# A change to a kernel

A Trainium2 kernel in Tile. Each change is traced through the code before it is run; then its result is given, and at the end why.

## The inputs

From the reference program:

~~~python
kernel_name = 'mk_adj_resnorm_d2_adj_256_4a4ca0'
~~~

The reference program's inputs, by name, type and shape:

~~~text
x: float32 [64, 256, 256]
adj: float32 [64, 256, 256]
L0_gnn_W: float32 [256, 256]
L0_gnn_b: float32 [256]
L0_gnn_alpha: float32 [1]
L1_gnn_w_se: float32 [3, 256]
L1_gnn_b_se: float32 [3]
L1_gnn_conv1_w: float32 [256, 256, 1]
L1_gnn_bn1_g: float32 [256]
L1_gnn_bn1_b: float32 [256]
L1_gnn_bn1_m: float32 [256]
L1_gnn_bn1_v: float32 [256]
L1_gnn_conv2_w: float32 [256, 256, 17]
L1_gnn_bn2_g: float32 [256]
L1_gnn_bn2_b: float32 [256]
L1_gnn_bn2_m: float32 [256]
L1_gnn_bn2_v: float32 [256]
L1_gnn_w_msg: float32 [256, 256]
L1_gnn_b_msg: float32 [256]
L1_gnn_w_ih: float32 [768, 512]
L1_gnn_b_ih: float32 [768]
L1_gnn_w_hh: float32 [768, 256]
L1_gnn_b_hh: float32 [768]
~~~

## The kernel

This version passes the check below.

~~~python
import math
from contextlib import ExitStack
import concourse.bass as bass
import concourse.tile as tile
from concourse import mybir
from concourse.masks import make_identity
from concourse._compat import with_exitstack
F32 = mybir.dt.float32
AF = mybir.ActivationFunctionType
ALU = mybir.AluOpType
AX = mybir.AxisListType
P = 128
LN_EPS = 1e-5
BN_EPS = 1e-5
MIN_ALPHA = 1e-10
def bcast_rows(v, n, rows=P):
    return bass.AP(tensor=v.tensor, offset=v.offset, ap=[[0, rows], [1, n]])
@with_exitstack
def kernel_body(
    ctx: ExitStack,
    tc: tile.TileContext,
    x: bass.AP,
    adj: bass.AP,
    w0T: bass.AP,
    b0: bass.AP,
    alpha: bass.AP,
    w_seT: bass.AP,
    b_se: bass.AP,
    conv1T: bass.AP,
    bn1_g: bass.AP,
    bn1_b: bass.AP,
    bn1_m: bass.AP,
    bn1_v: bass.AP,
    conv2T: bass.AP,
    bn2_g: bass.AP,
    bn2_b: bass.AP,
    bn2_m: bass.AP,
    bn2_v: bass.AP,
    w_msgT: bass.AP,
    b_msg: bass.AP,
    w_ihT: bass.AP,
    b_ih: bass.AP,
    w_hhT: bass.AP,
    b_hh: bass.AP,
    out: bass.AP,
):
    nc = tc.nc
    B, N, D = x.shape
    TAPS = conv2T.shape[1]
    PAD = TAPS // 2
    NSE = w_seT.shape[1]
    NCH = N // P
    DCH = D // P
    FL, NT = 48, 32
    GT = N // NT
    Q = P // GT
    NQ = B // Q
    assert N == 256 and D == 256 and B % Q == 0 and TAPS == FL - NT + 1 and FL == 3 * NT // 2
    const = ctx.enter_context(tc.tile_pool(name="const", bufs=1))
    dram = ctx.enter_context(tc.tile_pool(name="dram", bufs=1, space=bass.MemoryType.DRAM))
    ps = ctx.enter_context(tc.tile_pool(name="ps", bufs=4, space=bass.MemoryType.PSUM))
    psacc = ctx.enter_context(tc.tile_pool(name="psacc", bufs=4, space=bass.MemoryType.PSUM))
    loads = ctx.enter_context(tc.tile_pool(name="loads", bufs=2))
    work = ctx.enter_context(tc.tile_pool(name="work", bufs=2))
    freq = ctx.enter_context(tc.tile_pool(name="freq", bufs=1))
    small = ctx.enter_context(tc.tile_pool(name="small", bufs=4))
    def bank(name):
        return ps.tile([P, 512], F32, tag="bank", name=name)
    def accbank(name):
        return psacc.tile([P, 512], F32, tag="acc", name=name)
    xin, ain = {}, {}
    def load(g):
        if g >= B:
            return
        ain[g] = loads.tile([P, NCH, N], F32, name="adj_t")
        nc.sync.dma_start(ain[g], adj[g].rearrange("(c p) m -> p c m", p=P))
        xin[g] = loads.tile([P, NCH, D], F32, name="x_t")
        nc.sync.dma_start(xin[g], x[g].rearrange("(c p) f -> p c f", p=P))
    w0 = const.tile([P, DCH, D], F32)
    b0_t = const.tile([P, D], F32)
    wc1 = const.tile([P, DCH, D + NSE], F32)
    bc1 = const.tile([P, D + NSE], F32)
    wmsg = const.tile([P, DCH, D], F32)
    bmsg_t = const.tile([P, D], F32)
    alpha_t = const.tile([P, 1], F32)
    load(0)
    nc.sync.dma_start(alpha_t, bcast_rows(alpha, 1))
    load(1)
    nc.scalar.dma_start(w0, w0T.rearrange("(k p) o -> p k o", p=P))
    nc.scalar.dma_start(b0_t, bcast_rows(b0, D))
    nc.scalar.dma_start(wc1[:, :, :D], conv1T.rearrange("(k p) o -> p k o", p=P))
    nc.scalar.dma_start(wc1[:, :, D:], w_seT.rearrange("(k p) o -> p k o", p=P))
    nc.scalar.dma_start(wmsg, w_msgT.rearrange("(k p) o -> p k o", p=P))
    ident = const.tile([P, P], F32)
    make_identity(nc, ident)
    neg_half = const.tile([P, 4], F32)
    nc.vector.memset(neg_half, -0.5)
    nc.vector.tensor_scalar(alpha_t, alpha_t, MIN_ALPHA, None, op0=ALU.max)
    scols = const.tile([P, NCH, P], F32, name="scols")
    nc.gpsimd.memset(scols, 0.0)
    for c in (NSE, 32 + NSE):
        nc.gpsimd.memset(scols[:, :, c : c + 1], 1.0)
    HALF = 3 * DCH // 2
    wrz = const.tile([P, 7, HALF, D], F32)
    B11, B21, B22, T1, T2, T3, T4 = range(7)
    wn = const.tile([P, 3 * DCH, D], F32)
    brz_t = const.tile([P, 2, D], F32)
    bn_t = const.tile([P, 2, D], F32)
    bn2_bias = const.tile([P, DCH], F32)
    def batch_norms(pool):
        vectors = pool.tile([16, P], F32, name="bn_in")
        for i, a in enumerate((bn1_g, bn2_g, bn1_b, bn2_b, bn1_m, bn2_m, bn1_v, bn2_v)):
            nc.sync.dma_start(vectors[2 * i : 2 * i + 2], a.rearrange("(c p) -> c p", p=P))
        scale = pool.tile([P, D], F32, name="scale")
        yield
        p = bank("p_bn")
        nc.tensor.transpose(p[:, :16], vectors, ident[:16, :16])
        cols = pool.tile([P, 4, 4], F32, name="bn")
        nc.vector.tensor_copy(cols.rearrange("p i n -> p (i n)"), p[:, :16])
        g, b, m, v = (cols[:, i, :] for i in range(4))
        nc.vector.tensor_scalar(v, v, BN_EPS, None, op0=ALU.add)
        nc.gpsimd.tensor_tensor(v, v, neg_half, op=ALU.pow)
        nc.vector.tensor_mul(g, g, v)
        nc.vector.tensor_mul(m, m, g)
        nc.vector.tensor_sub(b, b, m)
        nc.vector.tensor_copy(bn2_bias, b[:, 2:4])
        ones = pool.tile([P, P], F32, name="ones")
        nc.vector.memset(ones, 1.0)
        rows = [bank("p_norm") for _ in range(2)]
        for i, col in enumerate((g[:, 0:1], g[:, 1:2], b[:, 0:1], b[:, 1:2], g[:, 2:3], g[:, 3:4])):
            diagonal = pool.tile([P, P], F32, name="diagonal", bufs=2)
            nc.vector.tensor_scalar(diagonal, ident, col, None, op0=ALU.mult)
            nc.tensor.matmul(rows[i // 4][:, i % 4 * P : (i % 4 + 1) * P], ones, diagonal, start=True, stop=True)
        nc.scalar.activation(scale, rows[1][:, :D], AF.Copy, scale=2.0 / FL)
        nc.vector.tensor_mul(
            wc1[:, :, :D], wc1[:, :, :D], rows[0][:, :D].unsqueeze(1).to_broadcast([P, DCH, D])
        )
        nc.vector.tensor_copy(bc1[:, :D], rows[0][:, D:])
        yield scale
    FREQ = tuple(3 * k for k in (-4, 2, -6, 1, 5, -7, -3)) + tuple(3 * k + 1 for k in (*range(8), *range(-8, 0)))
    NF = len(FREQ)
    RE = (1, 4, 6, 8, 9, 10, 11) + tuple(range(16, 32))
    IM = (3, 5, 7, 12, 13, 14, 15) + tuple(range(32, 48))
    NU = NF + 1
    GC = 5
    GW = 52
    NPARTS = 13
    KT = GC * TAPS
    TR = 16
    fm_rows = 2 * P + NT
    fm0 = P - PAD
    fm = dram.tile([fm_rows, FL], F32, name="fm")
    ud = [dram.tile([NU * GC, GW, D], F32, name=f"ud{i}") for i in range(3)]
    fwd = const.tile([P, GT // 2 + 2, FL], F32)
    DFT_W = {}
    def tables(pool):
        period = pool.tile([1, 25 * FL], F32, name="period")
        for k in range(FL):
            nc.vector.memset(period[:, k::FL], math.cos(2 * math.pi * k / FL))
        def wave(f, sine, n):
            first = 0 if not sine else (3 * FL // 4 if f > 0 else FL // 4)
            return period[:, first : first + abs(f) * (n - 1) + 1 : abs(f)]
        fwd_row = pool.tile([1, FL, FL], F32, name="fwd_row")
        w_row = pool.tile([1, TAPS, 2, NU], F32, name="w_row")
        zeros = pool.tile([NT, FL * fm_rows // NT], F32, name="zeros")
        nc.gpsimd.memset(zeros, 0.0)
        nc.gpsimd.dma_start(fm.rearrange("(p r) f -> p (r f)", p=NT), zeros)
        for r in range(2):
            nc.vector.memset(w_row[:, :, r, NF], (0.5, 1.0)[r])
        nc.vector.memset(w_row[:, 1::2, 1, NF], 0.0)
        for n, f in enumerate(FREQ):
            nc.vector.tensor_copy(w_row[:, :, 0, n], wave(f, False, TAPS))
            nc.vector.tensor_copy(w_row[:, :, 1, n], wave(f, True, TAPS))
        wd = dram.tile([TAPS, 2 * NU], F32, name="wd")
        nc.sync.dma_start(wd.unsqueeze(0), w_row.rearrange("p t h n -> p t (h n)"))
        wt = pool.tile([KT, 2 * NU], F32, name="wt")
        for c in range(GC):
            nc.sync.dma_start(wt[c * TR : (c + 1) * TR], wd[:TR])
        nc.sync.dma_start(wt[GC * TR :], bcast_rows(wd[TR], 2 * NU, GC))
        mask = pool.tile([KT, GC], F32, name="mask")
        dft_w = DFT_W[0] = pool.tile([KT, 2, NU, GC], F32, name="dft_w")
        nc.vector.tensor_reduce(
            mask, ident[:KT, : GC * TR].rearrange("p (c t) -> p c t", c=GC), AX.X, ALU.add
        )
        nc.vector.tensor_add(mask, mask, ident[:KT, GC * TR : KT])
        nc.vector.tensor_mul(
            dft_w.rearrange("p h n c -> p (h n) c"), wt.unsqueeze(2).to_broadcast([KT, 2 * NU, GC]),
            mask.unsqueeze(1).to_broadcast([KT, 2 * NU, GC]),
        )
        for r in range(2):
            nc.vector.memset(fwd_row[:, :, 2 * r], 1.0)
        nc.vector.memset(fwd_row[:, 1::2, 2], -1.0)
        for n, f in enumerate(FREQ):
            nc.vector.tensor_copy(fwd_row[:, :, RE[n]], wave(f, False, FL))
            nc.vector.tensor_copy(fwd_row[:, :, IM[n]], wave(-f, True, FL))
        nc.sync.dma_start(fm[fm0 : fm0 + FL].unsqueeze(0), fwd_row)
        for j in range(GT // 2 + 2):
            first = fm0 + PAD - NT * (j - 1)
            nc.sync.dma_start(fwd[:, j, :], fm[first : first + P])
    TAPS_OF = {}
    def load_taps(pool, n):
        if n == NPARTS:
            return
        ng = GW // NPARTS
        tp = TAPS_OF[n] = pool.tile([KT, ng, D], F32, name="taps", bufs=2)
        def taps(c, t, count, step):
            channel = min(c * GW + n * ng, D - ng)
            return bass.AP(
                tensor=conv2T.tensor, offset=conv2T.offset + (channel * TAPS + t) * D,
                ap=[[step * D, count], [TAPS * D, ng], [1, D]],
            )
        for c in range(GC):
            nc.sync.dma_start(tp[c * TR : (c + 1) * TR], taps(c, 0, TR, 1))
        nc.sync.dma_start(tp[GC * TR : KT - 1], taps(0, TR, GC - 1, GW * TAPS))
        nc.sync.dma_start(tp[KT - 1 :], taps(GC - 1, TR, 1, 1))
    def weights(pool, n, scale):
        ng = GW // NPARTS
        load_taps(pool, n + 1)
        tp = TAPS_OF.pop(n)
        nc.vector.tensor_mul(tp, tp, scale[:KT].unsqueeze(1).to_broadcast([KT, ng, D]))
        m = NU * GC
        us = [pool.tile([m, ng, D], F32, name=f"u_set{i}", bufs=2) for i in range(4)]
        for i in range(2):
            for j in range(0, ng, 2):
                p = accbank("p_u").rearrange("p (g o) -> p g o", g=2)
                for h in range(2):
                    nc.tensor.matmul(
                        p[:m, h], DFT_W[0][:, i].rearrange("p n c -> p (n c)"), tp[:, j + h], start=True, stop=True
                    )
                nc.scalar.copy(us[i][:, j : j + 2], p[:m])
            if i == 1:
                nc.vector.tensor_sub(us[3], us[1], us[0])
                nc.gpsimd.tensor_tensor(us[2], us[0], us[1], op=ALU.add)
                for d, u in zip(ud, (us[0], us[3], us[2])):
                    nc.gpsimd.dma_start(d[:, n * ng : (n + 1) * ng], u)
            yield
    def layernorm(y, engine, eps=LN_EPS):
        chunks = range(y.shape[1])
        st = small.tile([P, NCH, nc.vector.BN_STATS_DIM], F32, name="ln_st")
        mv = small.tile([P, NCH, nc.vector.BN_AGGR_DIM], F32, name="ln_mv")
        rs = small.tile([P, NCH], F32, name="ln_rs")
        for c in chunks:
            nc.vector.bn_stats(st[:, c, :], y[:, c, :])
            nc.vector.bn_aggr(mv[:, c, :], st[:, c, :])
        nc.vector.tensor_scalar(rs[:, : len(chunks)], mv[:, : len(chunks), 1], eps, None, op0=ALU.add)
        nc.gpsimd.tensor_tensor(rs[:, : len(chunks)], rs[:, : len(chunks)], neg_half[:, : len(chunks)], op=ALU.pow)
        if engine is nc.vector:
            for c in chunks:
                nc.vector.tensor_scalar(
                    y[:, c, :], y[:, c, :], mv[:, c, 0:1], rs[:, c : c + 1], op0=ALU.subtract, op1=ALU.mult
                )
        else:
            mr = small.tile([P, NCH], F32, name="ln_mr")
            nc.vector.scalar_tensor_tensor(mr[:, : len(chunks)], mv[:, : len(chunks), 0], -1.0, rs[:, : len(chunks)], op0=ALU.mult, op1=ALU.mult)
            for c in chunks:
                nc.scalar.activation(
                    y[:, c, :], y[:, c, :], AF.Identity, bias=mr[:, c : c + 1], scale=rs[:, c : c + 1]
                )
    xc_d = [dram.tile([Q, N, D], F32, name=f"xc_d{q}") for q in range(NQ)]
    x1_d = [dram.tile([Q, N, D], F32, name=f"x1_d{q}") for q in range(NQ)]
    xn_d = [dram.tile([P, 2 * DCH, N], F32, name=f"xn_d{g}") for g in range(B)]
    ADJT, DIS, XB, X1, XN, MSG, AT = {}, {}, {}, {}, {}, {}, {}
    def layer0(g):
        a_t, x_t = ain.pop(g), xin.pop(g)
        adjT = work.tile([P, NCH, 3, P], F32, name="adjT", bufs=3)
        ADJT[g] = adjT
        deg = small.tile([P, NCH], F32, name="deg")
        if g < 2:
            nc.vector.tensor_reduce(deg, a_t, AX.X, ALU.add)
        else:
            for c in range(NCH):
                nc.scalar.activation(adjT[:, c, 0:2, :].rearrange("p n q -> p (n q)"), a_t[:, c, :], AF.Copy, accum_out=deg[:, c : c + 1])
        nc.vector.scalar_tensor_tensor(deg, deg, 0.0, deg, op0=ALU.is_equal, op1=ALU.add)
        dis = small.tile([P, NCH], F32, name="dis")
        nc.gpsimd.tensor_tensor(dis, deg, neg_half[:, :NCH], op=ALU.pow)
        adeg = small.tile([P, NCH], F32, name="adeg")
        nc.vector.tensor_scalar(adeg, deg, alpha_t, None, op0=ALU.mult)
        p = bank("p_adjT").rearrange("p (c n) -> p c n", c=NCH)
        for mc in range(NCH):
            for c in range(NCH):
                nc.tensor.transpose(p[:, mc, c * P : (c + 1) * P], a_t[:, c, mc * P : (mc + 1) * P], ident)
        nc.scalar.copy(adjT[:, :, 0:3:2, :], p.rearrange("p c (n q) -> p c n q", q=P))
        for mc in range(NCH):
            nc.vector.scalar_tensor_tensor(
                adjT[:, mc, 1, :], ident, adeg[:, mc : mc + 1], adjT[:, mc, 2 * mc, :],
                op0=ALU.mult, op1=ALU.add,
            )
        x1 = work.tile([P, NCH, D], F32, name="x1")
        X1[g] = x1
        for c in range(NCH):
            nc.scalar.activation(x1[:, c, :], x_t[:, c, :], AF.Copy, scale=dis[:, c : c + 1])
        nc.gpsimd.tensor_tensor(x_t, x_t, b0_t.unsqueeze(1).to_broadcast([P, NCH, D]), op=ALU.add)
        yield
        hT = work.tile([P, DCH, N], F32, name="hT", bufs=1)
        p = bank("p_hT").rearrange("p (k n) -> p k n", k=DCH)
        for k in range(DCH):
            for mc in range(NCH):
                nc.tensor.matmul(
                    p[:, k, :], x1[:, mc, k * P : (k + 1) * P],
                    adjT[:, mc, 1 - mc : 3 - mc, :].rearrange("p n q -> p (n q)"),
                    start=mc == 0, stop=mc == NCH - 1,
                )
        nc.scalar.copy(hT, p)
        yield
        p = bank("p_out0").rearrange("p (c o) -> p c o", c=NCH)
        for c in range(NCH):
            for k in range(DCH):
                nc.tensor.matmul(
                    p[:, c, :], hT[:, k, c * P : (c + 1) * P], w0[:, k, :], start=k == 0, stop=k == DCH - 1
                )
        for c in range(NCH):
            nc.vector.scalar_tensor_tensor(
                x1[:, c, :], p[:, c, :], dis[:, c : c + 1], x_t[:, c, :], op0=ALU.mult, op1=ALU.add
            )
        layernorm(x1, nc.scalar)
        nc.scalar.dma_start(x1_d[g // Q][g % Q].rearrange("(c p) d -> p c d", p=P), x1)
        yield
    def layer1(g, V, place):
        x1, adjT = X1.pop(g), ADJT.pop(g)
        xn = work.tile([P, 2 * DCH, N], F32, name="xn")
        x1T = xn[:, :DCH]
        p = bank("p_x1T").rearrange("p (k n) -> p k n", k=DCH)
        for k in range(DCH):
            for c in range(NCH):
                nc.tensor.transpose(p[:, k, c * P : (c + 1) * P], x1[:, c, k * P : (k + 1) * P], ident)
        nc.scalar.copy(x1T, p)
        yield
        h = work.tile([P, NCH, D + NSE], F32, name="h", bufs=1)
        for c in range(NCH):
            p = bank("p_conv1")[:, : D + NSE]
            for k in range(DCH):
                nc.tensor.matmul(
                    p, x1T[:, k, c * P : (c + 1) * P], wc1[:, k, :], start=k == 0, stop=k == DCH - 1
                )
            nc.vector.tensor_tensor(h[:, c, :], p, bc1, op=ALU.add)
        nc.scalar.activation(h[:, :, :D], h[:, :, :D], AF.Relu)
        s3 = h[:, :, D:]
        cols = scols.rearrange("p c (q r) -> p c q r", r=32)
        nc.vector.tensor_copy(cols[:, :, :, :NSE], s3.unsqueeze(2).to_broadcast([P, NCH, 4, NSE]))
        sq3 = small.tile([P, NCH, NSE], F32, name="sq3")
        nc.vector.scalar_tensor_tensor(sq3, s3, -1.0, s3, op0=ALU.mult, op1=ALU.mult)
        nsq = small.tile([P, NCH], F32, name="nsq")
        nc.vector.tensor_reduce(nsq, sq3, AX.X, ALU.add)
        nc.vector.tensor_scalar(
            cols[:, :, 2:4, NSE], nsq.unsqueeze(2).to_broadcast([P, NCH, 2]), 0.5, None, op0=ALU.mult
        )
        yield
        msg = work.tile([P, NCH, D], F32, name="msg", bufs=1)
        p = bank("p_msg").rearrange("p (c d) -> p c d", c=NCH)
        for c in range(NCH):
            for k in range(DCH):
                nc.tensor.matmul(
                    p[:, c, :], x1T[:, k, c * P : (c + 1) * P], wmsg[:, k, :], start=k == 0, stop=k == DCH - 1
                )
        nc.vector.tensor_tensor(msg, p, bmsg_t.unsqueeze(1).to_broadcast([P, NCH, D]), op=ALU.add)
        nc.scalar.activation(msg, msg, AF.Relu)
        yield
        mid = GT // 2
        for k in range(DCH):
            p = bank("p_dft")
            for c, t0, t1 in ((0, 0, mid + 1), (1, mid - 1, GT)):
                first = t0 + 1 - c * mid
                nc.tensor.matmul(
                    p[:, t0 * FL : t1 * FL], h[:, c, k * P : (k + 1) * P],
                    fwd[:, first : first + t1 - t0, :].rearrange("p t f -> p (t f)"),
                    start=c == 0, stop=True, skip_group_check=c == 1,
                )
            nc.scalar.copy(
                V[:, :, k, place * GT : (place + 1) * GT],
                p[:, : GT * FL].rearrange("p (t f) -> p f t", f=FL),
            )
        yield
        p = bank("p_rows")
        for c in range(NCH):
            nc.tensor.transpose(p[:, c * P : (c + 1) * P], scols[:, c, :], ident)
        dl = work.tile([64, N], F32, name="dist_l", bufs=1)
        nc.scalar.copy(dl, p[0:64, :N])
        dr = work.tile([64, N], F32, name="dist_r", bufs=1)
        nc.vector.tensor_copy(dr, p[64:P, :N])
        yield
        aT = work.tile([P, NCH, 2, P], F32, name="aT", bufs=1)
        for c in range(NCH):
            rows = slice(32 * c, 32 * c + 32)
            p = bank("p_dist")[:, :N]
            nc.tensor.matmul(p, dl[rows, c * P : (c + 1) * P], dr[rows, :], start=True, stop=True)
            nc.scalar.activation(aT[:, c].rearrange("p n q -> p (n q)"), p, AF.Exp, bias=nsq[:, c : c + 1], scale=2.0)
        nc.vector.tensor_mul(aT, aT, adjT[:, :, 0:3:2, :])
        yield
        p = bank("p_nmp").rearrange("p (k n) -> p k n", k=DCH)
        for k in range(DCH):
            for mc in range(NCH):
                nc.tensor.matmul(
                    p[:, k, :], msg[:, mc, k * P : (k + 1) * P], aT[:, mc].rearrange("p n q -> p (n q)"),
                    start=mc == 0, stop=mc == NCH - 1,
                )
        nc.scalar.copy(xn[:, DCH:], p)
        nc.scalar.dma_start(xn_d[g], xn)
        yield
    VM = freq.tile([P, FL, D], F32, name="VM")
    V, M = VM.rearrange("p f (k q) -> p f k q", k=DCH), VM
    def load_u(n, i):
        u = ustream.tile([P, DCH, D], F32, name="u")
        nc.sync.dma_start(
            u, ud[i][n * GC : (n + 1) * GC].rearrange("c g o -> (c g) o")[:D].rearrange("(k p) o -> p k o", p=P)
        )
        return u
    def product(p, j, v, u):
        for k in range(DCH):
            nc.tensor.matmul(p[:, j * D : (j + 1) * D], v[:, k, :], u[:, k, :], start=k == 0, stop=k == DCH - 1)
    def half(p):
        return p.rearrange("p (j o) -> p j o", j=2)
    PAIRS = [(0,), (1, 2), (3, 4), (5, 6)] + [(7 + i, 15 + i) for i in (0, 4, 1, 5, 2, 6, 3, 7)]
    STEPS = len(PAIRS)
    AB = {}
    def of_pair(T, at, step):
        first, last = at[PAIRS[step][0]], at[PAIRS[step][-1]]
        return T[:, first : last + 1 : max(last - first, 1)]
    def sums(step):
        AB[step] = freq.tile([P, 2, DCH, P], F32, name="ab", bufs=2)
        nc.vector.tensor_add(AB[step][:, : len(PAIRS[step])], of_pair(V, RE, step), of_pair(V, IM, step))
    def products(step):
        ab = AB.pop(step)
        if step + 1 < STEPS:
            sums(step + 1)
        if step == 0:
            p = accbank("p_real")
            for r in range(2):
                product(p, r, V[:, 2 * r], load_u(NF, r))
            nc.scalar.copy(M[:, 0:3:2, :], half(p))
            sub2(M[:, 0, :], M[:, 2, :])
            yield
        count = len(PAIRS[step])
        re, im = of_pair(M, RE, step), of_pair(M, IM, step)
        p = {}
        for t, v in ((1, of_pair(V, RE, step)), (0, ab), (2, of_pair(V, IM, step))):
            q = accbank(f"p_k{t}")
            for j, n in enumerate(PAIRS[step]):
                product(q, j, v[:, j], load_u(n, t))
            p[t] = half(q)[:, :count]
            if t == 0:
                nc.scalar.copy(re, p[0])
            elif t == 2:
                nc.vector.tensor_add(im, re, p[1])
                nc.vector.tensor_sub(re, re, p[2])
            yield
    def sub2(lo, hi):
        nc.vector.tensor_sub(hi, lo, hi)
        nc.vector.scalar_tensor_tensor(lo, lo, 2.0, hi, op0=ALU.mult, op1=ALU.subtract)
    def add2(lo, hi):
        nc.vector.tensor_add(hi, lo, hi)
        nc.vector.scalar_tensor_tensor(lo, lo, 2.0, hi, op0=ALU.mult, op1=ALU.subtract)
    def blocks(first, by, count=1):
        return bass.AP(
            tensor=M.tensor, offset=M.offset + first * D, ap=[list(M.ap[0]), [by * D, 2], [1, count * D]]
        )
    def four(re, im):
        by = im - re
        sub2(blocks(re, by, 2), blocks(re + 2, by, 2))
        sub2(blocks(re, by), blocks(re + 1, by))
        add2(M[:, re + 2, :], M[:, im + 3, :])
        sub2(M[:, im + 2, :], M[:, re + 3, :])
    stt = nc.vector.scalar_tensor_tensor
    def real_part(t, x, y, angle):
        c, s = math.cos(angle), math.sin(angle)
        if abs(c) >= abs(s):
            stt(t, y, -s / c, x, op0=ALU.mult, op1=ALU.add)
            return c
        stt(t, x, c / s, y, op0=ALU.mult, op1=ALU.subtract)
        return s
    def imaginary_part(t, x, y, angle):
        c, s = math.cos(angle), math.sin(angle)
        if abs(c) >= abs(s):
            stt(t, x, s / c, y, op0=ALU.mult, op1=ALU.add)
            return c
        stt(t, y, c / s, x, op0=ALU.mult, op1=ALU.add)
        return s
    def turned(re, im, angle):
        t = freq.tile([P, 2, D], F32, name="turn", bufs=3)
        x, y = M[:, re, :], M[:, im, :]
        real_part(t[:, int(re > im), :], x, y, angle)
        return imaginary_part(t[:, int(re < im), :], x, y, angle), t
    ORDER = (0, 2, 1, 3, 4, 6, 5, 7)
    def real_transform():
        sub2(M[:, 0:3:2, :], M[:, 1:4:2, :])
        yield
        sub2(M[:, 4:6, :].rearrange("p a o -> p (a o)"), M[:, 6:8, :].rearrange("p a o -> p (a o)"))
        add2(M[:, 6, :], M[:, 7, :])
        r = math.sqrt(0.5)
        for i, by in enumerate((-1.0, 1.0, -r, r)):
            stt(M[:, 4 + i, :], M[:, 4 + i, :], by, M[:, i, :], op0=ALU.mult, op1=ALU.add)
        stt(M[:, 0:4, :], M[:, 0:4, :], 2.0, M[:, 4:8, :], op0=ALU.mult, op1=ALU.subtract)
        yield
        four(8, 12)
        yield
        nc.vector.tensor_sub(M[:, 8, :], M[:, 0, :], M[:, 8, :])
        nc.vector.tensor_add(M[:, 12, :], M[:, 4, :], M[:, 12, :])
        for i, x, y in ((1, 9, 13), (2, 10, 14), (3, 15, 11)):
            angle = math.pi * ORDER[i] / 8
            t = freq.tile([P, 2, D], F32, name="turn", bufs=3)
            by = real_part(t[:, 0, :], M[:, x, :], M[:, y, :], angle)
            imaginary_part(t[:, 1, :], M[:, x, :], M[:, y, :], angle)
            stt(M[:, 8 + i, :], t[:, 0, :], -by, M[:, i, :], op0=ALU.mult, op1=ALU.add)
            stt(M[:, 12 + i, :], t[:, 1, :], by, M[:, 4 + i, :], op0=ALU.mult, op1=ALU.add)
            yield
        stt(M[:, 0:8, :], M[:, 0:8, :], 2.0, M[:, 8:16, :], op0=ALU.mult, op1=ALU.subtract)
        yield
    CR, CI = 16, 32
    def complex_begin(step):
        i = PAIRS[step][0] - 7
        sub2(blocks(CR + i, 16), blocks(CR + i + 8, 16))
        yield
        if i >= 4:
            i -= 4
            sub2(blocks(CR + i, 16), blocks(CR + i + 4, 16))
            yield
            add2(M[:, CR + 8 + i, :], M[:, CI + 12 + i, :])
            sub2(M[:, CI + 8 + i, :], M[:, CR + 12 + i, :])
            yield
    def four_turned(re, im, angle):
        by, low = abs(re - im), min(re, im)
        z = [blocks(low + i, by) for i in range(4)]
        c2, t2 = turned(re + 2, im + 2, 2 * angle)
        stt(z[2], t2, -c2, z[0], op0=ALU.mult, op1=ALU.add)
        stt(z[0], t2, c2, z[0], op0=ALU.mult, op1=ALU.add)
        yield
        c1, t1 = turned(re + 1, im + 1, angle)
        c3, t3 = turned(re + 3, im + 3, 3 * angle)
        stt(z[3], t3, -c3 / c1, t1, op0=ALU.mult, op1=ALU.add)
        stt(t1, t3, c3 / c1, t1, op0=ALU.mult, op1=ALU.add)
        stt(z[1], t1, -c1, z[0], op0=ALU.mult, op1=ALU.add)
        stt(z[0], t1, c1, z[0], op0=ALU.mult, op1=ALU.add)
        yield
        for lo, hi, by in ((re + 2, im + 3, c1), (im + 2, re + 3, -c1)):
            stt(M[:, hi, :], M[:, hi, :], by, M[:, lo, :], op0=ALU.mult, op1=ALU.add)
            stt(M[:, lo, :], M[:, lo, :], 2.0, M[:, hi, :], op0=ALU.mult, op1=ALU.subtract)
        yield
    def output(q, n, re, im):
        plain = M[:, n // 8 * 8 + ORDER.index(n % 8), :]
        x, y = M[:, re, :], M[:, im, :]
        t = freq.tile([P, 2, D], F32, name="turn", bufs=3)
        by = [real_part(t[:, j, :], x, y, 2 * math.pi * (n + 16 * j) / FL) for j in range(2)]
        low = min(re, im)
        for j in range(2):
            stt(M[:, low + 16 * j, :], t[:, j, :], by[j], plain, op0=ALU.mult, op1=ALU.add)
        nc.sync.dma_start(
            xc_d[q].rearrange("g (t a b) d -> (g t) a b d", a=2, b=16)[:, :, n, :], M[:, low : low + 17 : 16, :]
        )
    def complex_end(q):
        four(CR, CI)
        yield
        for outs in (((0, 0, 0), (8, 1, 0)), ((4, 2, 0), (12, 3, 1))):
            for n, i, exchanged in outs:
                output(q, n, (CR, CI)[exchanged] + i, (CI, CR)[exchanged] + i)
            yield
        add2(M[:, CR + 4 : CR + 6, :], M[:, CI + 6 : CI + 8, :])
        sub2(M[:, CI + 4 : CI + 6, :], M[:, CR + 6 : CR + 8, :])
        yield
        for n, re, im, angle in ((2, CR + 4, CI + 4, math.pi / 4), (6, CI + 6, CR + 6, 3 * math.pi / 4)):
            low = min(re, im)
            c, t = turned(re + 1, im + 1, angle)
            stt(blocks(low + 1, 16), t, -c, blocks(low, 16), op0=ALU.mult, op1=ALU.add)
            stt(blocks(low, 16), t, c, blocks(low, 16), op0=ALU.mult, op1=ALU.add)
            yield
            output(q, n, re, im)
            output(q, n + 8, re + 1, im + 1)
            yield
        for n, re, im, angle in ((1, CR + 8, CI + 8, math.pi / 8), (3, CI + 12, CR + 12, 3 * math.pi / 8)):
            yield from four_turned(re, im, angle)
            output(q, n, re, im)
            output(q, n + 8, re + 1, im + 1)
            yield
            output(q, n + 4, re + 2, im + 2)
            output(q, n + 12, im + 3, re + 3)
            yield
    GATE, CONV, SUMS = {}, {}, {}
    def load_conv(g):
        CONV[g] = gate.tile([P, NCH, D], F32, name="xc_g")
        nc.sync.dma_start(CONV[g], xc_d[g // Q][g % Q].rearrange("(c p) d -> p c d", p=P))
    def load_gate(g):
        x1 = gate.tile([P, NCH, D], F32, name="x1_g")
        nc.sync.dma_start(x1, x1_d[g // Q][g % Q].rearrange("(c p) d -> p c d", p=P))
        inputs = gate.tile([P, 3 * DCH, N], F32, name="inputs")
        nc.sync.dma_start(inputs[:, : 2 * DCH], xn_d[g])
        GATE[g] = x1, inputs
    def residual(g):
        nc.gpsimd.dma_start(
            CONV[g], x1_d[g // Q][g % Q].rearrange("(c p) d -> p c d", p=P), accum_op=ALU.add
        )
    def transposed(g):
        xc = CONV.pop(g)
        xcT = GATE[g][1][:, 2 * DCH :]
        p = bank("p_xcT").rearrange("p (k n) -> p k n", k=DCH)
        for k in range(DCH):
            for c in range(NCH):
                nc.tensor.transpose(p[:, k, c * P : (c + 1) * P], xc[:, c, k * P : (k + 1) * P], ident)
        for k in range(DCH):
            nc.scalar.activation(xcT[:, k], p[:, k], AF.Relu, bias=bn2_bias[:, k : k + 1])
    def halves(inputs):
        return [inputs[:, i * HALF : (i + 1) * HALF, c * P : (c + 1) * P] for c in range(2) for i in range(2)]
    def input_sums(g):
        A11, A12, A21, A22 = halves(GATE[g][1])
        S = SUMS[g] = gate.tile([P, 4, HALF, P], F32, name="sums", bufs=1)
        nc.gpsimd.tensor_tensor(S[:, 2], A11, A21, op=ALU.subtract)
        nc.gpsimd.tensor_tensor(S[:, 0], A21, A22, op=ALU.add)
        nc.gpsimd.tensor_tensor(S[:, 1], S[:, 0], A11, op=ALU.subtract)
        nc.gpsimd.tensor_tensor(S[:, 3], A12, S[:, 1], op=ALU.subtract)
    def gru(g):
        following = g % Q + 1 < Q
        (x1, inputs), S = GATE.pop(g), SUMS.pop(g)
        trz = gate.tile([P, 4, D], F32, name="trz", bufs=1)
        nn = gate.tile([P, NCH, D], F32, name="nn", bufs=1)
        if following:
            load_gate(g + 1)
        A11, A12, A21, A22 = halves(inputs)
        def block(p, j, a, b):
            for k in range(HALF):
                nc.tensor.matmul(
                    p[:, j * D : (j + 1) * D], a[:, k], wrz[:, b, k], start=k == 0, stop=k == HALF - 1
                )
        p15, p26 = accbank("p_rz"), accbank("p_rz")
        block(p15, 0, A11, B11)
        block(p26, 0, A12, B21)
        block(p15, 1, S[:, 0], T1)
        block(p26, 1, S[:, 1], T2)
        yield
        if following:
            residual(g + 1)
        first = gate.tile([P, 2, D], F32, name="first", tag="gn")
        nc.vector.tensor_add(first, half(p15), brz_t)
        nc.vector.tensor_add(trz[:, 0:2], first[:, 0:1].to_broadcast([P, 2, D]), half(p26))
        p7, p34 = accbank("p_rz"), accbank("p_rz")
        block(p7, 0, S[:, 2], T3)
        block(p34, 0, S[:, 3], B22)
        block(p34, 1, A22, T4)
        nc.vector.tensor_add(trz[:, 3], trz[:, 1], p7[:, :D])
        nc.vector.tensor_add(trz[:, 1:3], trz[:, 1:4:2], half(p34))
        nc.scalar.activation(trz[:, 0:4:2], trz[:, 0:4:2], AF.Tanh, scale=0.5)
        nc.vector.tensor_add(trz[:, 1:4:2], trz[:, 1:4:2], first[:, 1:2].to_broadcast([P, 2, D]))
        nc.scalar.activation(trz[:, 1:4:2], trz[:, 1:4:2], AF.Tanh, scale=0.5)
        if following:
            transposed(g + 1)
        yield
        for c in range(NCH):
            terms = [(inputs[:, k, c * P : (c + 1) * P], wn[:, k]) for k in range(3 * DCH)]
            if c == 0 and following:
                input_sums(g + 1)
            if c == 1 and g % Q + 2 < Q:
                load_conv(g + 2)
            p = accbank("p_n")
            for o, part in ((1, terms[:DCH]), (0, terms[DCH:])):
                for j, (lhsT, w) in enumerate(part):
                    nc.tensor.matmul(
                        p[:, o * D : (o + 1) * D], lhsT, w, start=j == 0, stop=j == len(part) - 1
                    )
            gn = gate.tile([P, 2, D], F32, name="gn")
            nc.vector.tensor_add(gn, p.rearrange("p (i d) -> p i d", i=2), bn_t)
            nc.vector.scalar_tensor_tensor(
                gn[:, 1, :], trz[:, 2 * c], 1.0, gn[:, 1, :], op0=ALU.add, op1=ALU.mult
            )
            nc.vector.scalar_tensor_tensor(
                gn[:, 0, :], gn[:, 1, :], 0.5, gn[:, 0, :], op0=ALU.mult, op1=ALU.add
            )
            nc.scalar.activation(nn[:, c, :], gn[:, 0, :], AF.Tanh)
            if g == B - 1:
                part = slice(c, c + 1)
            elif c == NCH - 1:
                part = slice(0, NCH)
            else:
                yield
                continue
            y, t, n = x1[:, part], trz[:, 1:4:2][:, part], nn[:, part]
            nc.vector.scalar_tensor_tensor(y, t, 3.0, y, op0=ALU.add, op1=ALU.mult)
            nc.vector.scalar_tensor_tensor(n, t, 1.0, n, op0=ALU.subtract, op1=ALU.mult)
            nc.vector.tensor_sub(y, y, n)
            layernorm(y, nc.scalar, 4 * LN_EPS)
            nc.scalar.dma_start(out[g].rearrange("(c p) d -> p c d", p=P)[:, part], y)
            yield
    def merge(main, other, every=1):
        for i, _ in enumerate(main):
            yield
            if i % every == every - 1 and next(other, "end") != "end":
                yield
        yield from other
    def chain(*stages):
        for stage in stages:
            yield from stage
    def take(stage, n):
        for _ in range(n):
            if next(stage, "end") == "end":
                return
            yield
    def both(a, b):
        while [s for s in (a, b) if next(s, "end") != "end"]:
            yield
    def run(stage):
        for _ in stage:
            pass
    PLACES = (("other",), ("layer0",), (), (), ("layer0",), ("other", "layer0"), ())
    def graphs(first, part, V, others):
        for i in part:
            load(first + i + 3)
            given = {"layer0": layer0(first + i + 2) if i + 2 < Q else iter(()), "other": others[i]}
            for piece, _ in enumerate(layer1(first + i, V, i)):
                yield
                for name in PLACES[piece]:
                    if next(given[name], "end") != "end":
                        yield
            yield from given["other"]
    with tc.tile_pool(name="setup", bufs=1) as setup:
        norms = batch_norms(setup)
        next(norms)
        load_taps(setup, 0)
        nc.sync.dma_start(bmsg_t, bcast_rows(b_msg, D))
        nc.sync.dma_start(bc1[:, D:], bcast_rows(b_se, NSE))
        run(merge(layer0(0), layer0(1)))
        scale2 = next(norms)
        tables(setup)
        load(2)
        def gate_weights():
            for b, half_inputs, cols in ((B11, 0, 0), (T1, 0, 1), (B21, 1, 0), (B22, 1, 1)):
                at = slice(cols * D, (cols + 1) * D)
                if half_inputs == 0:
                    parts = ((slice(0, DCH), w_hhT), (slice(DCH, HALF), w_ihT[D : D + P]))
                else:
                    parts = ((slice(0, 1), w_ihT[D + P :]), (slice(1, HALF), w_ihT[:D]))
                for k, w in parts:
                    nc.sync.dma_start(wrz[:, b, k], w[:, at].rearrange("(k p) o -> p k o", p=P))
            for k, w in ((0, w_hhT), (DCH, w_ihT[D:]), (2 * DCH, w_ihT[:D])):
                nc.sync.dma_start(wn[:, k : k + DCH], w[:, 2 * D :].rearrange("(k p) o -> p k o", p=P))
            yield
            yield
            for to, a, b in ((T3, B22, T1), (T1, T1, B11), (T2, B22, T1), (T4, B21, T2)):
                nc.vector.tensor_sub(wrz[:, to], wrz[:, a], wrz[:, b])
            yield
        more_weights = gate_weights()
        others = [weights(setup, i, scale2) for i in range(NPARTS)]
        others += [take(more_weights, 1) for i in range(NPARTS, Q)]
        run(graphs(0, range(Q), V, others))
        bih_t = setup.tile([P, 3 * D], F32, name="bih", tag="taps", bufs=2)
        nc.sync.dma_start(bih_t, bcast_rows(b_ih, 3 * D))
        bhh_t = setup.tile([P, 3 * D], F32, name="bhh", tag="taps", bufs=2)
        nc.sync.dma_start(bhh_t, bcast_rows(b_hh, 3 * D))
        brz = brz_t.rearrange("p i d -> p (i d)")
        nc.vector.tensor_add(brz, bih_t[:, : 2 * D], bhh_t[:, : 2 * D])
        nc.vector.tensor_sub(brz_t[:, 1], brz_t[:, 1], brz_t[:, 0])
        nc.vector.tensor_copy(bn_t[:, 0, :], bih_t[:, 2 * D :])
        nc.vector.tensor_copy(bn_t[:, 1, :], bhh_t[:, 2 * D :])
    ustream = ctx.enter_context(tc.tile_pool(name="ustream", bufs=6))
    gate = ctx.enter_context(tc.tile_pool(name="gate", bufs=2))
    ahead = ctx.enter_context(tc.tile_pool(name="ahead", bufs=1))
    AHEAD = 6
    V2 = ahead.tile([P, FL, DCH, AHEAD * GT], F32, name="V2")
    EARLY = 4
    def gates(q, part):
        for i in part:
            if i == 0:
                load_conv(q * Q)
                load_gate(q * Q)
                yield
                load_conv(q * Q + 1)
                residual(q * Q)
                yield
                transposed(q * Q)
                yield
                input_sums(q * Q)
                yield
            yield from gru(q * Q + i)
    def nothing():
        return iter(())
    late = nothing()
    for q in range(NQ):
        first = (q + 1) * Q
        more = q + 1 < NQ
        end = complex_end(q)
        if more:
            if q:
                others = [both(take(late, 3 if i % 3 == 0 else 2), take(end, 2)) for i in range(AHEAD)]
            else:
                others = [nothing() for _ in range(AHEAD)]
            begin = chain(merge(layer0(first), layer0(first + 1)), graphs(first, range(AHEAD), V2, others))
        sums(0)
        real = real_transform()
        for step in range(STEPS):
            if step < 4:
                run(products(step))
            else:
                run(merge(products(step), take(real, 1)))
                run(complex_begin(step))
            if q:
                run(take(late, (0, 1, 1, 1, 1, 1, 2, 1, 2, 1, 2, 1)[step]))
            else:
                run(take(begin, 2 + step // 4))
        run(real)
        if not q:
            run(merge(begin, end, 3))
        elif more:
            run(merge(merge(take(late, 20), take(begin, 6), 3), take(end, 5), 5))
            run(begin)
        else:
            run(merge(late, end, 2))
        if more:
            run(late)
            run(end)
            for f in range(0, FL, 12):
                nc.scalar.copy(V[:, f : f + 12, :, : AHEAD * GT], V2[:, f : f + 12])
            early = gates(q, range(EARLY))
            others = [take(early, 2) for _ in range(Q)]
            run(graphs(first, range(AHEAD, Q), V, others))
            run(early)
            late = gates(q, range(EARLY, Q))
        else:
            run(gates(q, range(Q)))
_OUT = ((64, 256, 256), "float32")
def kernel(**inputs):
    import numpy as _np
    import concourse.bacc as _bacc
    import concourse.tile as _tile
    from concourse import mybir as _mybir
    from concourse.bass_utils import run_bass_kernel_spmd as _run
    i = {k: _np.asarray(v) for k, v in inputs.items()}
    given = {
        "x": i["x"],
        "adj": i["adj"],
        "w0T": i["L0_gnn_W"].T,
        "b0": i["L0_gnn_b"],
        "alpha": i["L0_gnn_alpha"],
        "w_seT": i["L1_gnn_w_se"].T,
        "b_se": i["L1_gnn_b_se"],
        "conv1T": i["L1_gnn_conv1_w"][:, :, 0].T,
        "bn1_g": i["L1_gnn_bn1_g"],
        "bn1_b": i["L1_gnn_bn1_b"],
        "bn1_m": i["L1_gnn_bn1_m"],
        "bn1_v": i["L1_gnn_bn1_v"],
        "conv2T": i["L1_gnn_conv2_w"].transpose(1, 2, 0),
        "bn2_g": i["L1_gnn_bn2_g"],
        "bn2_b": i["L1_gnn_bn2_b"],
        "bn2_m": i["L1_gnn_bn2_m"],
        "bn2_v": i["L1_gnn_bn2_v"],
        "w_msgT": i["L1_gnn_w_msg"].T,
        "b_msg": i["L1_gnn_b_msg"],
        "w_ihT": i["L1_gnn_w_ih"].T,
        "b_ih": i["L1_gnn_b_ih"],
        "w_hhT": i["L1_gnn_w_hh"].T,
        "b_hh": i["L1_gnn_b_hh"],
    }
    nc = _bacc.Bacc("TRN2", target_bir_lowering=False, num_devices=1)
    arrays, args = {}, []
    for name, a in given.items():
        a = _np.ascontiguousarray(a)
        arrays[f"in_{name}_dram"] = a
        args.append(nc.dram_tensor(f"in_{name}_dram", a.shape, _mybir.dt.from_np(a.dtype), kind="ExternalInput").ap())
    shape, dtype = _OUT
    args.append(nc.dram_tensor("out_dram", shape, _mybir.dt.from_np(_np.dtype(dtype)), kind="ExternalOutput").ap())
    with _tile.TileContext(nc) as tc:
        kernel_body(tc, *args)
    r = _run(nc, [arrays], core_ids=[0])
    return r.results[0]["out_dram"]
~~~

## The check

Each version is built for the chip and then run in the instruction-level simulator with its race detector on. The run must end, and the outputs must be finite and agree with the reference within bounds. A version can fail by a data race, a semaphore race, a deadlock, NaN or inf, wrong values, a read of memory that it has not written, or a refusal by the build. The simulator fills memory that was never written with NaN and refuses most reads of bytes that still belong to an earlier tile. Tile gives a tile its slot at its first write; tiles of one tag take their slots in the order in which the code first writes them, while other ready work may be reordered; a deadlock over slots is found when the kernel is built.

## Change 1, to the kernel above

~~~diff
--- before.py
+++ after.py
@@ -68,6 +68,9 @@
         return ps.tile([P, 512], F32, tag="bank", name=name)
     def accbank(name):
         return psacc.tile([P, 512], F32, tag="acc", name=name)
+    marks = []
+    def mark(op):
+        marks.append(op.ins)
     xin, ain = {}, {}
     def load(g):
         if g >= B:
@@ -309,8 +312,10 @@
                     p[:, c, :], hT[:, k, c * P : (c + 1) * P], w0[:, k, :], start=k == 0, stop=k == DCH - 1
                 )
         for c in range(NCH):
-            nc.vector.scalar_tensor_tensor(
-                x1[:, c, :], p[:, c, :], dis[:, c : c + 1], x_t[:, c, :], op0=ALU.mult, op1=ALU.add
+            mark(
+                nc.vector.scalar_tensor_tensor(
+                    x1[:, c, :], p[:, c, :], dis[:, c : c + 1], x_t[:, c, :], op0=ALU.mult, op1=ALU.add
+                )
             )
         layernorm(x1, nc.scalar)
         nc.scalar.dma_start(x1_d[g // Q][g % Q].rearrange("(c p) d -> p c d", p=P), x1)
@@ -332,7 +337,7 @@
                 nc.tensor.matmul(
                     p, x1T[:, k, c * P : (c + 1) * P], wc1[:, k, :], start=k == 0, stop=k == DCH - 1
                 )
-            nc.vector.tensor_tensor(h[:, c, :], p, bc1, op=ALU.add)
+            mark(nc.vector.tensor_tensor(h[:, c, :], p, bc1, op=ALU.add))
         nc.scalar.activation(h[:, :, :D], h[:, :, :D], AF.Relu)
         s3 = h[:, :, D:]
         cols = scols.rearrange("p c (q r) -> p c q r", r=32)
@@ -352,7 +357,7 @@
                 nc.tensor.matmul(
                     p[:, c, :], x1T[:, k, c * P : (c + 1) * P], wmsg[:, k, :], start=k == 0, stop=k == DCH - 1
                 )
-        nc.vector.tensor_tensor(msg, p, bmsg_t.unsqueeze(1).to_broadcast([P, NCH, D]), op=ALU.add)
+        mark(nc.vector.tensor_tensor(msg, p, bmsg_t.unsqueeze(1).to_broadcast([P, NCH, D]), op=ALU.add))
         nc.scalar.activation(msg, msg, AF.Relu)
         yield
         mid = GT // 2
@@ -384,7 +389,7 @@
             p = bank("p_dist")[:, :N]
             nc.tensor.matmul(p, dl[rows, c * P : (c + 1) * P], dr[rows, :], start=True, stop=True)
             nc.scalar.activation(aT[:, c].rearrange("p n q -> p (n q)"), p, AF.Exp, bias=nsq[:, c : c + 1], scale=2.0)
-        nc.vector.tensor_mul(aT, aT, adjT[:, :, 0:3:2, :])
+        mark(nc.vector.tensor_mul(aT, aT, adjT[:, :, 0:3:2, :]))
         yield
         p = bank("p_nmp").rearrange("p (k n) -> p k n", k=DCH)
         for k in range(DCH):
@@ -456,8 +461,11 @@
     def four(re, im):
         by = im - re
         sub2(blocks(re, by, 2), blocks(re + 2, by, 2))
+        yield
         sub2(blocks(re, by), blocks(re + 1, by))
+        yield
         add2(M[:, re + 2, :], M[:, im + 3, :])
+        yield
         sub2(M[:, im + 2, :], M[:, re + 3, :])
     stt = nc.vector.scalar_tensor_tensor
     def real_part(t, x, y, angle):
@@ -490,7 +498,7 @@
             stt(M[:, 4 + i, :], M[:, 4 + i, :], by, M[:, i, :], op0=ALU.mult, op1=ALU.add)
         stt(M[:, 0:4, :], M[:, 0:4, :], 2.0, M[:, 4:8, :], op0=ALU.mult, op1=ALU.subtract)
         yield
-        four(8, 12)
+        run(four(8, 12))
         yield
         nc.vector.tensor_sub(M[:, 8, :], M[:, 0, :], M[:, 8, :])
         nc.vector.tensor_add(M[:, 12, :], M[:, 4, :], M[:, 12, :])
@@ -520,58 +528,61 @@
         by, low = abs(re - im), min(re, im)
         z = [blocks(low + i, by) for i in range(4)]
         c2, t2 = turned(re + 2, im + 2, 2 * angle)
+        yield
         stt(z[2], t2, -c2, z[0], op0=ALU.mult, op1=ALU.add)
         stt(z[0], t2, c2, z[0], op0=ALU.mult, op1=ALU.add)
         yield
         c1, t1 = turned(re + 1, im + 1, angle)
+        yield
         c3, t3 = turned(re + 3, im + 3, 3 * angle)
+        yield
         stt(z[3], t3, -c3 / c1, t1, op0=ALU.mult, op1=ALU.add)
         stt(t1, t3, c3 / c1, t1, op0=ALU.mult, op1=ALU.add)
+        yield
         stt(z[1], t1, -c1, z[0], op0=ALU.mult, op1=ALU.add)
         stt(z[0], t1, c1, z[0], op0=ALU.mult, op1=ALU.add)
         yield
         for lo, hi, by in ((re + 2, im + 3, c1), (im + 2, re + 3, -c1)):
             stt(M[:, hi, :], M[:, hi, :], by, M[:, lo, :], op0=ALU.mult, op1=ALU.add)
             stt(M[:, lo, :], M[:, lo, :], 2.0, M[:, hi, :], op0=ALU.mult, op1=ALU.subtract)
-        yield
+            yield
     def output(q, n, re, im):
         plain = M[:, n // 8 * 8 + ORDER.index(n % 8), :]
         x, y = M[:, re, :], M[:, im, :]
         t = freq.tile([P, 2, D], F32, name="turn", bufs=3)
         by = [real_part(t[:, j, :], x, y, 2 * math.pi * (n + 16 * j) / FL) for j in range(2)]
+        yield
         low = min(re, im)
         for j in range(2):
             stt(M[:, low + 16 * j, :], t[:, j, :], by[j], plain, op0=ALU.mult, op1=ALU.add)
         nc.sync.dma_start(
             xc_d[q].rearrange("g (t a b) d -> (g t) a b d", a=2, b=16)[:, :, n, :], M[:, low : low + 17 : 16, :]
         )
+        yield
     def complex_end(q):
-        four(CR, CI)
-        yield
-        for outs in (((0, 0, 0), (8, 1, 0)), ((4, 2, 0), (12, 3, 1))):
-            for n, i, exchanged in outs:
-                output(q, n, (CR, CI)[exchanged] + i, (CI, CR)[exchanged] + i)
-            yield
+        yield from four(CR, CI)
+        yield
+        for n, i, exchanged in ((0, 0, 0), (8, 1, 0), (4, 2, 0), (12, 3, 1)):
+            yield from output(q, n, (CR, CI)[exchanged] + i, (CI, CR)[exchanged] + i)
         add2(M[:, CR + 4 : CR + 6, :], M[:, CI + 6 : CI + 8, :])
+        yield
         sub2(M[:, CI + 4 : CI + 6, :], M[:, CR + 6 : CR + 8, :])
         yield
         for n, re, im, angle in ((2, CR + 4, CI + 4, math.pi / 4), (6, CI + 6, CR + 6, 3 * math.pi / 4)):
             low = min(re, im)
             c, t = turned(re + 1, im + 1, angle)
+            yield
             stt(blocks(low + 1, 16), t, -c, blocks(low, 16), op0=ALU.mult, op1=ALU.add)
             stt(blocks(low, 16), t, c, blocks(low, 16), op0=ALU.mult, op1=ALU.add)
             yield
-            output(q, n, re, im)
-            output(q, n + 8, re + 1, im + 1)
-            yield
+            yield from output(q, n, re, im)
+            yield from output(q, n + 8, re + 1, im + 1)
         for n, re, im, angle in ((1, CR + 8, CI + 8, math.pi / 8), (3, CI + 12, CR + 12, 3 * math.pi / 8)):
             yield from four_turned(re, im, angle)
-            output(q, n, re, im)
-            output(q, n + 8, re + 1, im + 1)
-            yield
-            output(q, n + 4, re + 2, im + 2)
-            output(q, n + 12, im + 3, re + 3)
-            yield
+            yield from output(q, n, re, im)
+            yield from output(q, n + 8, re + 1, im + 1)
+            yield from output(q, n + 4, re + 2, im + 2)
+            yield from output(q, n + 12, im + 3, re + 3)
     GATE, CONV, SUMS = {}, {}, {}
     def load_conv(g):
         CONV[g] = gate.tile([P, NCH, D], F32, name="xc_g")
@@ -626,14 +637,14 @@
         if following:
             residual(g + 1)
         first = gate.tile([P, 2, D], F32, name="first", tag="gn")
-        nc.vector.tensor_add(first, half(p15), brz_t)
+        mark(nc.vector.tensor_add(first, half(p15), brz_t))
         nc.vector.tensor_add(trz[:, 0:2], first[:, 0:1].to_broadcast([P, 2, D]), half(p26))
         p7, p34 = accbank("p_rz"), accbank("p_rz")
         block(p7, 0, S[:, 2], T3)
         block(p34, 0, S[:, 3], B22)
         block(p34, 1, A22, T4)
         nc.vector.tensor_add(trz[:, 3], trz[:, 1], p7[:, :D])
-        nc.vector.tensor_add(trz[:, 1:3], trz[:, 1:4:2], half(p34))
+        mark(nc.vector.tensor_add(trz[:, 1:3], trz[:, 1:4:2], half(p34)))
         nc.scalar.activation(trz[:, 0:4:2], trz[:, 0:4:2], AF.Tanh, scale=0.5)
         nc.vector.tensor_add(trz[:, 1:4:2], trz[:, 1:4:2], first[:, 1:2].to_broadcast([P, 2, D]))
         nc.scalar.activation(trz[:, 1:4:2], trz[:, 1:4:2], AF.Tanh, scale=0.5)
@@ -653,7 +664,7 @@
                         p[:, o * D : (o + 1) * D], lhsT, w, start=j == 0, stop=j == len(part) - 1
                     )
             gn = gate.tile([P, 2, D], F32, name="gn")
-            nc.vector.tensor_add(gn, p.rearrange("p (i d) -> p i d", i=2), bn_t)
+            mark(nc.vector.tensor_add(gn, p.rearrange("p (i d) -> p i d", i=2), bn_t))
             nc.vector.scalar_tensor_tensor(
                 gn[:, 1, :], trz[:, 2 * c], 1.0, gn[:, 1, :], op0=ALU.add, op1=ALU.mult
             )
@@ -669,7 +680,7 @@
                 yield
                 continue
             y, t, n = x1[:, part], trz[:, 1:4:2][:, part], nn[:, part]
-            nc.vector.scalar_tensor_tensor(y, t, 3.0, y, op0=ALU.add, op1=ALU.mult)
+            mark(nc.vector.scalar_tensor_tensor(y, t, 3.0, y, op0=ALU.add, op1=ALU.mult))
             nc.vector.scalar_tensor_tensor(n, t, 1.0, n, op0=ALU.subtract, op1=ALU.mult)
             nc.vector.tensor_sub(y, y, n)
             layernorm(y, nc.scalar, 4 * LN_EPS)
@@ -695,6 +706,14 @@
     def run(stage):
         for _ in stage:
             pass
+    def paced(main, other, every=1):
+        marks.clear()
+        for _ in main:
+            for i in marks[every - 1 :: every]:
+                with tc.issue_after(i):
+                    next(other, "end")
+            del marks[: len(marks) // every * every]
+            yield
     PLACES = (("other",), ("layer0",), (), (), ("layer0",), ("other", "layer0"), ())
     def graphs(first, part, V, others):
         for i in part:
@@ -774,7 +793,7 @@
         end = complex_end(q)
         if more:
             if q:
-                others = [both(take(late, 3 if i % 3 == 0 else 2), take(end, 2)) for i in range(AHEAD)]
+                others = [take(late, 3 if i % 3 == 0 else 2) for i in range(AHEAD)]
             else:
                 others = [nothing() for _ in range(AHEAD)]
             begin = chain(merge(layer0(first), layer0(first + 1)), graphs(first, range(AHEAD), V2, others))
@@ -792,12 +811,12 @@
                 run(take(begin, 2 + step // 4))
         run(real)
         if not q:
-            run(merge(begin, end, 3))
+            run(paced(begin, end))
         elif more:
-            run(merge(merge(take(late, 20), take(begin, 6), 3), take(end, 5), 5))
-            run(begin)
+            run(paced(chain(merge(take(late, 20), take(begin, 6), 3), begin), end))
         else:
-            run(merge(late, end, 2))
+            run(paced(late, end))
+            run(end)
         if more:
             run(late)
             run(end)
~~~

### Trace

1. The diff in order:
- `marks`/`mark` hold `op.ins` in a Python list.
- `layer0` marks the two `x1` writes that read `p_out0`.
- `layer1` marks the two `h` writes, the `msg` add and the `aT` multiply.
- `four` becomes a generator, and `real_transform` calls `run(four(8, 12))`.
- `four_turned`, `output` and `complex_end` gain yields. They touch rows of `M`, tag `turn` (bufs=3) and DRAM `xc_d[q]`.
- `gru` marks `first`, `trz[:, 1:3]`, `gn` and `y`.
- `paced` advances `end` once per mark inside `tc.issue_after(i)`.
- `others` for q>0 no longer includes `take(end, 2)`.
- The run after `real` uses `paced`. No tile, shape, bank or tag is added.

2. Does any call of a new generator go unexecuted? `four` has two callers, `run(four(8, 12))` and `yield from four(CR, CI)`. `complex_begin` uses only `sub2` and `add2`. `output` is called only from `complex_end`: one `yield from` in the loop over (0,0,0), (8,1,0), (4,2,0), (12,3,1), two in the n=2/6 loop and four in the n=1/3 loop. That is 4 + 2·2 + 2·4 = 16 outputs with n = 0,8,4,12,2,10,6,14,1,9,5,13,3,11,7,15, every one once. `run` is defined later in the same function, but `real_transform` executes only in the q loop, after it. No call is lost.

3. Does `real_transform` keep its piece count for `take(real, 1)`? `run(four(8, 12))` consumes the inner yields, leaving the single outer yield. The steps 4..11 therefore advance it as before.

4. Does the arithmetic in `end` keep its order? In `four_turned` the order stays t2, z[2], z[0], t1, t3, z[3], t1, z[1], z[0], then the two row pairs. The new yields only cut it. `z`, `c1`, `c3` and `t1` are generator locals, so another generator cannot rebind them. In `output`, `plain`, `x`, `y` and `by` survive the yield likewise. In `complex_end`, the four early outputs use the same (re, im): (16,32), (17,33), (18,34), and for n=12 `(CI, CR)`, i.e. re=35, im=19. Same values.

5. Can something enter at a new yield and alter `M`? For q=0 the main is `begin`: `layer0` writes `adjT`, `x1` and `hT`, while `graphs(..., V2, ...)` makes `layer1` write `V2`, not `V`. For q=1,2 the main adds `late`, which writes gate tiles. For q=3 it is `late` alone. None names `M`. The copies `V[:, f : f + 12, ...]` come after `run(end)`. So no foreign write lands between two pieces.

6. Could `end` start before the transform it reads? `end = complex_end(q)` runs nothing when created. With q>0, `begin` is not advanced in the STEPS loop; with q=0 `others` are `nothing()`. The first `next` on `end` is in `paced`, after `run(real)` and after all `complex_begin(step)`.

7. Is `end` complete before its readers? For q=0..2, `run(late)` and `run(end)` precede the V copies and `gates(q, range(EARLY))`, which reads `xc_d[q]`. For q=3, `run(paced(late, end))` is followed by `run(end)` and then `gates(q, range(Q))`. If marks are fewer than pieces, the rest is drained there; if more, `next(other, "end")` returns harmlessly.

8. Does the list handling in `paced` hold? `marks.clear()` runs on the first `next`, before main starts, so stale marks from setup or the steps go. With every=1, a piece of `gru` that adds two marks (`first`, `trz[:, 1:3]`) gives `marks[0::1]` of two entries, two advances, then `del marks[:2]`. A piece with none gives no advance. `end` itself calls no marked line, so the list does not grow inside the loop. Marks left after `paced` are cleared at the next call.

9. Does the order of `late` and `begin` change? Before, i=0 had `both(take(late,3), take(end,2))`, with 3 yields; now it has 3. i=1 had max(2,2)=2; now 2. The inner `merge(take(late, 20), take(begin, 6), 3)` is the same, and `begin` follows through `chain`. So the order of first writes for tags such as `bank`, `acc`, `gn` and `adjT` stays.

10. Can tag `turn` run out of 3 slots? In the middle case `four_turned(24, 40)`, t2 is last read by `z[0]` before t1 is first written. t1 and t3 then live together, 2 slots. The following `output` takes a third, and the next finds a free one: t1's last reader `stt(z[0], t1, ...)` is already traced. No tile has an accessor traced after the first write three tiles later. Slots close.

11. Can the `issue_after` edges form a cycle? Each mark, e.g. the `aT` multiply, is traced during the step of `main`; the `end` piece is traced after it. So the edge runs from a later instruction to an earlier one, as data dependencies do. Every mark is a `nc.vector` instruction, and the pieces' `stt`, `tensor_sub` and `tensor_add` are on the same engine, so a NoSync edge needs only that queue's order. The Trainium skill (VectorE/ScalarE FIFO queues, PSUM page) states strict FIFO there. Program order satisfies all the `issue_after` edges: likely no cycle.

12. Do the edges replace a data wait? None is removed: the dependencies on `M`, `turn` and `xc_d` come from tile accesses. The edge carries no data, since marked instructions write `x1`, `h`, `msg`, `aT`, `first`, `trz`, `gn`. The sync DMA in `output` gets no edge, being on another engine, but reads `M` rows written by the preceding `stt`, which is tracked. A later write such as `stt(blocks(low + 1, 16), ...)` touching rows being sent gets its own tracked wait.

13. Does reading `.ins` or a returned value fail at build? The marked calls are `scalar_tensor_tensor`, `tensor_tensor`, `tensor_mul` and `tensor_add`. What these return is not in the printed lines; the documented forms chain `.then_inc` on an instruction's result, so a handle is returned. No evidence points to a failure.

14. Weighing: no operand, tile size or bank changes. The riskiest new access is the vector work of `end` ordered behind a mark while holding `turn` slots; it is likely closed by `next(other, "end")` always being traced after its mark. Residual risk lies in the builder's handling of the edges. The forecast is a pass.

Verdict before the run: it passes the check (chance of passing: 90 in 100).

### Result

The version passed the check.

## Why change 1 passed

A near version produced NaN or inf:

~~~text
NonfiniteError: xc_d3_124 has 16384 nan elements, 25%
~~~

From that version to this one:

~~~diff
--- before.py
+++ after.py
@@ -817,4 +817,5 @@
         else:
             run(paced(late, end))
+            run(end)
         if more:
             run(late)
~~~

The easiest place to break was q = 3. There `more` is false, so the later `run(end)` under `if more:` is skipped, and `run(paced(late, end))` advances `end` only once per mark.

Counts from the code:
- `late` is `gates(2, range(4, 16))`: 12 `gru` calls of 4 pieces.
- The STEPS loop takes 14 pieces, leaving the last two pieces of one call and 8 whole calls.
- Those give 3 + 8·5 = 43 marks.
- `end` yields 58 times: 14 up to the `sub2`, 12 in the n = 2/6 loop, and 16 in each pass of the n = 1/3 loop.
- 43 advances therefore stop at the first piece of the last pass, after its t2.

The outputs n = 3, 11, 7, 15 would never be issued. The added `run(end)` drains them before `run(gates(q, range(Q)))` loads `xc_d[q]`.

The near version differs only by that line. Its message names `xc_d3` with 16384 NaN, 25%: of one graph's 256·256 = 65536 elements, 4 of 16 outputs are missing. The deciding rule, that the simulator fills memory that was never written with NaN, is the check's; the piece counts come from the code. In the passing kernel, `merge(late, end, 2)` ended with `yield from other`, which drained `end`; `paced` has no such line.

The trace in hindsight. The forecast was right. Step 7 decided it: it saw that q = 3 needs its own `run(end)` before `gates(q, range(Q))`. It left the case conditional ("If marks are fewer than pieces"); the count is 43 marks against 58 yields, so the drain is required. Step 14 ranked the `turn` slots and edges as riskiest instead of this drain. One example in step 12 is false: `stt(blocks(low + 1, 16), ...)` touches no rows being sent. In `complex_end` it writes rows 21 and 37, then 23 and 39, before their own `output`, and `complex_end` rewrites no row that it has already sent; the step's conclusion does not need the example. Step 13 rested on left-out lines, the return value that carries `.ins`; the pass settles that these calls build, and that the edges of step 11 form no cycle in the build. The pass settles nothing about the chip.

To carry over. When an interleaving helper that drained its second generator is replaced by one that advances it per mark, count marks against yields on each branch and find the line that runs the remainder before its output is read.
